# Transformer block: top-2 expert feed-forward, multi-head attention, second feed-forward

A Trainium2 kernel in raw Bass, and a series of changes to it. Each change is traced through the code, then its result is given.

The kernel works through 16 batches of 512 tokens, with separate instruction streams per engine that are ordered by hand-placed semaphores. In `ffn`, PE computes the hidden tiles, ACT, DVE and Pool process them, and the same loop prepares the next pair of batches: normalisation statistics, transposes, router logits and the top-2 combine weights. That preparation shares one PSUM bank, `p_prep`, in which PE leaves transposes and logits and in which `norm_var` and `route` keep some intermediates when they get `kept`; the others live in the SBUF buffers `moment`, `small` and `one`. Semaphores such as `stats_done`, `route_step`, `z_ready` and `tanh_ready` count upwards over the run, and `Turn.count` and `Turn.half` compute the value to wait for per batch or per pair. `attention` follows the same style, with PE issuing scores and value products while ACT takes exponentials and the other engines normalise, pack and store.

## The inputs

The reference program's inputs, by name, type and shape:

~~~text
L0_attn_x: float32 [16, 512, 128]
L0_attn_Wq: float32 [128, 128]
L0_attn_bq: float32 [128]
L0_attn_Wk: float32 [128, 128]
L0_attn_bk: float32 [128]
L0_attn_Wv: float32 [128, 128]
L0_attn_bv: float32 [128]
L0_attn_Wo: float32 [128, 128]
L0_attn_bo: float32 [128]
L0_attn_head_mask: float32 [16]
L0_ffn_gate_w: float32 [8, 128]
L0_ffn_w_gate: float32 [8, 128, 176]
L0_ffn_w_up: float32 [8, 128, 176]
L0_ffn_w_down: float32 [8, 176, 128]
L0_ffn_sw_gate: float32 [128, 352]
L0_ffn_sw_up: float32 [128, 352]
L0_ffn_sw_down: float32 [352, 128]
~~~

## The kernel

This version passes the check below. Parts that the changes do not touch are left out, as marked.

~~~python
import concourse.bass as bass
from concourse import mybir
from contextlib import ExitStack
F32 = mybir.dt.float32
F32R = mybir.dt.float32r
BF16 = mybir.dt.bfloat16
ALU = mybir.AluOpType
ACT = mybir.ActivationFunctionType
AX = mybir.AxisListType
P = 128
D = 128
E, F, FS = 8, 176, 352
ROUTED, HID = E * F, E * F + FS
TILES = -(-HID // P)
RTILES = ROUTED // P
S = 512
NT = S // P
NB = 16
HEAD = 4
PARTS = 3
HEADS, HD = 16, 8
QUAD = 4
NQ = HEADS // QUAD
COLS = 32
PRODUCTS = ((0, 0), (0, 1), (1, 0))
ROWS = P // QUAD
MAX_PARTS = 2
STEP = ROWS // HD
HALVES = ((2, 3), (0, 1))
FIRST_USES = ("x", "q", "k", "v", "x1", "q1", "k1", "m0")
X_USES = ("m1", "o3", "norm", "out", "m2", "o0", "v", "x", "m3", "o1", "q", "k", "m0", "o2")
EPS = 1e-5
TOPK_EPS = 1e-20
SCALE = 2.5
assert ROUTED % P == 0
def width(f):
    return min(P, HID - f * P)
def max_row(m):
    return m * STEP + len(PRODUCTS)
class Turn:
    def __init__(self, j, k):
        self.j, self.k, self.par = j, k, k % 2
    def count(self, per, more=0):
        const = self.k * per + more
        return const if isinstance(self.j, int) else self.j * (2 * per) + const
    def half(self, per, more=0):
        const = (self.k // 2) * per + more
        return const if isinstance(self.j, int) else self.j * per + const
    def step(self, n):
        return Turn(self.j, self.k + n)
    def of(self, dram):
        return dram[self.k] if isinstance(self.j, int) else dram[self.j * 2 + self.k]
def need(eng, sem, value):
    if isinstance(value, int) and value <= 0:
        return
    eng.wait_ge(sem, value)
# ... lines 57 to 64 left out
def every_batch(eng, batch):
    for k in range(NB):
        batch(Turn(0, k), k == 0, k == NB - 1)
def setup(nc, dram, w, feed):
    with ExitStack() as ctx:
        sb = lambda name, shape: ctx.enter_context(nc.sbuf_tensor(name, shape, F32))
        sem = lambda name: ctx.enter_context(nc.semaphore(name))
# ... lines 72 to 82 left out
        bank = ctx.enter_context(nc.psum_tensor("p_setup", [P, S], F32))
# ... lines 84 to 157 left out
        def _(dve):
# ... lines 159 to 164 left out
            for n, (_, _, full, high, low) in enumerate(splits):
                dve.wait_ge(high_done, n + 1)
                nc.vector.tensor_tensor(low, full, high.bitcast(F32), ALU.subtract).then_inc(low_done, 1)
                if n == 0:
                    dve.wait_ge(ident_loaded, 16)
# ... lines 170 to 186 left out
def normalisation(nc, dve, x_in, xn, n, x_in_loaded, stats_done, var_ready, rstd_ready, normed, xn_turned):
    V = nc.vector
    STEPS = 3
    def norm_stats(b):
        dve.wait_ge(x_in_loaded[b.par], b.half(16, 16))
        for t in range(NT):
            last = V.bn_stats(n.stats[:, t, :], x_in[b.par][:, t, :])
        last.then_inc(stats_done, 1)
    def norm_var(b):
        even_mean, even_m2, odd_mean, odd_m2 = (n.stats[:, :, i] for i in (1, 2, 4, 5))
        dve.wait_ge(stats_done, b.count(STEPS, 1))
        V.tensor_tensor(n.mean_sum[:], even_mean, odd_mean, ALU.add)
        V.tensor_tensor(n.mean_diff[:], even_mean, odd_mean, ALU.subtract)
        V.tensor_tensor(n.m2[:], even_m2, odd_m2, ALU.add).then_inc(stats_done, 1)
        dve.wait_ge(stats_done, b.count(STEPS, 2))
        V.tensor_scalar(n.mean[:], n.mean_sum[:], 0.5, None, ALU.mult)
        V.scalar_tensor_tensor(n.diff2[:], n.mean_diff[:], 0.25, n.mean_diff[:], ALU.mult, ALU.mult)
        V.tensor_scalar(n.var_within[:], n.m2[:], 1.0 / D, EPS, ALU.mult, ALU.add).then_inc(stats_done, 1)
        dve.wait_ge(stats_done, b.count(STEPS, 3))
        need(dve, rstd_ready, b.count(1))
        V.tensor_tensor(n.var_eps[:], n.diff2[:], n.var_within[:], ALU.add).then_inc(var_ready, 1)
# ... lines 208 to 215 left out
def statistics(nc, dve, x_in, n, x_in_loaded, stats_done, var_ready, applied, steps_applied):
    V = nc.vector
    STEPS = 3
    def norm_stats(b):
        dve.wait_ge(x_in_loaded[b.par], b.half(16, 16))
        for t in range(NT):
            last = V.bn_stats(n.stats[:, t, :], x_in[b.par][:, t, :])
        last.then_inc(stats_done, 1)
    def norm_var(b):
        even_mean, even_m2, odd_mean, odd_m2 = (n.stats[:, :, i] for i in (1, 2, 4, 5))
        dve.wait_ge(stats_done, b.count(STEPS, 1))
        V.tensor_tensor(n.mean_sum[:], even_mean, odd_mean, ALU.add)
        V.tensor_tensor(n.mean_diff[:], even_mean, odd_mean, ALU.subtract)
        V.tensor_tensor(n.m2[:], even_m2, odd_m2, ALU.add).then_inc(stats_done, 1)
        dve.wait_ge(stats_done, b.count(STEPS, 2))
        need(dve, applied, b.count(steps_applied))
        V.tensor_scalar(n.mean[:], n.mean_sum[:], 0.5, None, ALU.mult)
        V.scalar_tensor_tensor(n.diff2[:], n.mean_diff[:], 0.25, n.mean_diff[:], ALU.mult, ALU.mult)
        V.tensor_scalar(n.var_within[:], n.m2[:], 1.0 / D, EPS, ALU.mult, ALU.add).then_inc(stats_done, 1)
        dve.wait_ge(stats_done, b.count(STEPS, 3))
        V.tensor_tensor(n.var_eps[:], n.diff2[:], n.var_within[:], ALU.add).then_inc(var_ready, 1)
    return norm_stats, norm_var
class AttentionFront:
    NORM_STEPS = 3
    PACK_DMA = (2 * len(PRODUCTS) + MAX_PARTS) * 16
    def __init__(self, nc, ctx, w, src):
        self.nc, self.w = nc, w
        sb = lambda n, shape, dt=F32: ctx.enter_context(nc.sbuf_tensor(f"attn_{n}", shape, dt))
        sem = lambda n: ctx.enter_context(nc.semaphore(f"attn_{n}"))
# ... lines 245 to 302 left out
    def operand_high(self, act, b, o, n):
        act.wait_ge(self.x_bank_drained, n + 1)
        if not isinstance(b.j, int) or b.k > 0:
            act.wait_ge(self.packed[1 - b.par], b.step(-1).half(self.PACK_DMA, self.PACK_DMA))
        self.nc.scalar.activation(self.high[o][:], self.full[o][:], ACT.Copy).then_inc(self.high_ready[o], 1)
    def centre(self, pool, b):
        per_row = self.norm.mean[:].unsqueeze(2).to_broadcast([P, NT, D])
        pool.wait_ge(self.var_ready, b.count(1, 1))
        self.nc.gpsimd.tensor_tensor(self.centred[:], self.x_in[b.par][:], per_row, ALU.subtract)\
            .then_inc(self.norm_step, 1)
    def root(self, pool, b):
        pool.wait_ge(self.var_ready, b.count(1, 1))
        self.nc.gpsimd.tensor_tensor(self.norm.rstd[:], self.norm.var_eps[:], self.w.minus_half[:, 0:NT], ALU.pow)\
            .then_inc(self.norm_step, 1)
    def scale(self, pool, b, turned):
        per_row = self.norm.rstd[:].unsqueeze(2).to_broadcast([P, NT, D])
        pool.wait_ge(self.norm_step, b.count(self.NORM_STEPS, 2))
        need(pool, self.x_bank_filled, turned)
        self.nc.gpsimd.tensor_tensor(self.xn[:], self.centred[:], per_row, ALU.mult).then_inc(self.norm_step, 1)
    def x_rest(self, pool, b):
        pool.wait_ge(self.xt_high_ready, b.count(1, 1))
        self.nc.gpsimd.tensor_tensor(self.xt_low[:], self.xt[:], self.xt_high[:].bitcast(F32),
                                     ALU.subtract).then_inc(self.xt_low_ready, 1)
    def operand_low(self, pool, b, o):
        pool.wait_ge(self.high_ready[o], b.count(1, 1))
        self.nc.gpsimd.tensor_tensor(self.low[o][:], self.full[o][:], self.high[o][:].bitcast(F32), ALU.subtract)\
            .then_inc(self.low_ready[o], 1)
    def values(self, dve, bank, b, n):
# ... lines 331 to 336 left out
class FeedBuffers:
    def __init__(self, nc, ctx):
        sb = lambda n, shape, dt=F32: ctx.enter_context(nc.sbuf_tensor(f"feed_{n}", shape, dt))
# ... lines 340 to 346 left out
        self.moment = {n: sb(n, [P, NT2]) for n in
                       ("mean_sum", "mean_diff", "m2", "mean", "diff2", "var_within", "var_eps", "rstd", "shift")}
        self.small = {n: sb(n, [P, NT2, E]) for n in
                      ("z", "tanh", "first_ranks", "first", "z2", "is_second", "second_ranks", "second",
                       "chosen", "denominator", "exps", "inverse", "scores", "picked", "combine", "rest")}
        self.one = {n: sb(n, [P, NT2]) for n in
                    ("top", "first_rank", "top2", "second_rank", "total", "total_inv", "sum2", "sum2_eps", "sum2_inv")}
        self.combine_parts = sb("combine_parts", [P, NT2, PARTS * E], BF16)
class Feed:
    ROUTE_PARTS = (2, 3, 3, 3, 4, 3, 4, 4)
    ROUTE_STEPS = sum(ROUTE_PARTS)
    EARLY_PARTS = 4
    STATS_STEPS = 4
    def __init__(self, nc, ctx, name, w, buffers, src):
        self.nc, self.w = nc, w
        sem = lambda n: ctx.enter_context(nc.semaphore(f"{name}_{n}"))
        pair = lambda make, n, *a: [make(f"{n}{i}", *a) for i in range(2)]
        self.x_in, self.xn, self.xt = buffers.x_in, buffers.xn, buffers.xt
        self.xt_high, self.xt_low, self.stats = buffers.xt_high, buffers.xt_low, buffers.stats
        self.moment, self.small, self.one = buffers.moment, buffers.small, buffers.one
        self.combine_parts = buffers.combine_parts
        self.x_in_loaded = pair(sem, "x_in_loaded")
        self.stats_done, self.var_ready, self.rstd_ready = sem("stats_done"), sem("var_ready"), sem("rstd_ready")
        self.shift_ready = sem("shift_ready")
        self.normed, self.xn_turned, self.xt_copied = sem("normed"), sem("xn_turned"), sem("xt_copied")
        self.xt_high_ready, self.xt_low_ready = sem("xt_high_ready"), sem("xt_low_ready")
        self.logits_ready, self.z_ready, self.tanh_ready = sem("logits_ready"), sem("z_ready"), sem("tanh_ready")
        self.route_step = sem("route_step")
        self.combine_turned, self.combine_copied = sem("combine_turned"), sem("combine_copied")
        self.src_b = src.rearrange("(b p t) d -> b p t d", p=P, t=NT)
    WIDE_IN_BANK = {"z": 1, "z2": 2, "is_second": 3, "second": 4, "chosen": 5, "denominator": 6, "inverse": 3,
                    "combine": 2, "rest": 1}
    NARROW_IN_BANK = {"first_rank": 0, "second_rank": 1, "total_inv": 2, "sum2": 3, "sum2_inv": 4,
                      "mean_sum": 5, "m2": 6, "mean": 7, "var_within": 0}
    def wide(self, name, bank):
        if bank is None or name not in self.WIDE_IN_BANK:
            return self.small[name][:]
        at = self.WIDE_IN_BANK[name] * 2 * NT * E
        return bank[:, at:at + 2 * NT * E].rearrange("p (t e) -> p t e", e=E)
    def narrow(self, name, bank):
        if bank is None or name not in self.NARROW_IN_BANK:
            return (self.one[name] if name in self.one else self.moment[name])[:]
        at = 7 * 2 * NT * E + self.NARROW_IN_BANK[name] * 2 * NT
        return bank[:, at:at + 2 * NT]
    def load_in(self, sp, b):
        need(sp, self.normed, b.count(1, -1))
        sp.dma_start(self.x_in[b.par][:], b.of(self.src_b)).then_inc(self.x_in_loaded[b.par], 16)
# ... lines 394 to 409 left out
    def norm_apply(self, act, b):
        act.wait_ge(self.shift_ready, b.half(1, 1))
        need(act, self.xn_turned, b.count(1, -1))
        for t in range(NT):
            at = b.par * NT + t
            last = self.nc.scalar.activation(self.xn[b.par][:, t, :], self.x_in[b.par][:, t, :], ACT.Identity,
                                        bias=self.moment["shift"][:, at:at + 1], scale=self.moment["rstd"][:, at:at + 1])
        last.then_inc(self.normed, 1)
    def xt_copy(self, act, bank, b):
        act.wait_ge(self.xn_turned, b.count(1, 1))
        need(act, self.logits_ready, b.half(1))
        need(act, self.xt_low_ready, b.count(1, -1))
        self.nc.scalar.activation(self.xt[b.par][:], bank[:], ACT.Copy).then_inc(self.xt_copied, 1)
    def xt_split(self, act, b):
        act.wait_ge(self.xt_copied, b.count(1, 1))
        self.nc.scalar.activation(self.xt_high[b.par][:], self.xt[b.par][:], ACT.Copy).then_inc(self.xt_high_ready, 1)
    def tanh(self, act, b):
        act.wait_ge(self.z_ready, b.half(1, 1))
        self.nc.scalar.activation(self.small["tanh"][:], self.small["z"][:], ACT.Tanh, scale=0.5).then_inc(self.tanh_ready, 1)
    def rstd_duo(self, pool, b):
        pool.wait_ge(self.var_ready, b.half(1, 1))
        need(pool, self.normed, b.count(1))
        self.nc.gpsimd.tensor_tensor(self.moment["rstd"][:], self.moment["var_eps"][:], self.w.minus_half[:],
                                ALU.pow).then_inc(self.rstd_ready, 1)
    def xt_rest(self, pool, b):
        pool.wait_ge(self.xt_high_ready, b.count(1, 1))
        self.nc.gpsimd.tensor_tensor(self.xt_low[b.par][:], self.xt[b.par][:], self.xt_high[b.par][:].bitcast(F32),
                                ALU.subtract).then_inc(self.xt_low_ready, 1)
    def norm_stats(self, dve, b):
        V = self.nc.vector
        dve.wait_ge(self.x_in_loaded[b.par], b.half(16, 16))
        for t in range(NT):
            last = V.bn_stats(self.stats[:, b.par * NT + t, :], self.x_in[b.par][:, t, :])
        last.then_inc(self.stats_done, 1)
    def norm_var(self, dve, b, part, kept=None):
        V, m = self.nc.vector, lambda name: self.narrow(name, kept)
        even_mean, even_m2, odd_mean, odd_m2 = (self.stats[:, :, i] for i in (1, 2, 4, 5))
        if part == 0:
            dve.wait_ge(self.stats_done, b.half(self.STATS_STEPS, 2))
            if kept is not None:
                need(dve, self.combine_copied, b.half(1))
            V.tensor_tensor(m("mean_sum"), even_mean, odd_mean, ALU.add)
            V.tensor_tensor(m("mean_diff"), even_mean, odd_mean, ALU.subtract)
            V.tensor_tensor(m("m2"), even_m2, odd_m2, ALU.add).then_inc(self.stats_done, 1)
        if part == 1:
            dve.wait_ge(self.stats_done, b.half(self.STATS_STEPS, 3))
            need(dve, self.shift_ready, b.half(1))
            V.tensor_scalar(m("mean"), m("mean_sum"), 0.5, None, ALU.mult)
            V.scalar_tensor_tensor(m("diff2"), m("mean_diff"), 0.25, m("mean_diff"), ALU.mult, ALU.mult)
            V.tensor_scalar(m("var_within"), m("m2"), 1.0 / D, EPS, ALU.mult, ALU.add
                            ).then_inc(self.stats_done, 1)
            dve.wait_ge(self.stats_done, b.half(self.STATS_STEPS, 4))
            need(dve, self.rstd_ready, b.half(1))
            V.tensor_tensor(m("var_eps"), m("diff2"), m("var_within"), ALU.add).then_inc(self.var_ready, 1)
        if part == 2:
            dve.wait_ge(self.rstd_ready, b.half(1, 1))
            need(dve, self.normed, b.count(1))
            V.scalar_tensor_tensor(m("shift"), m("mean"), -1.0, m("rstd"), ALU.mult, ALU.mult
                                   ).then_inc(self.shift_ready, 1)
    def route(self, dve, bank, b, part, kept=None):
        V = self.nc.vector
        wide, narrow = (lambda name: self.wide(name, kept)), (lambda name: self.narrow(name, kept))
        per_token = lambda a: a.unsqueeze(2).to_broadcast([P, 2 * NT, E])
        logits = bank[:, 0:2 * NT * E].rearrange("p (t e) -> p t e", e=E)
        z, rank = wide("z"), self.w.rank[:, 0:1, :].to_broadcast([P, 2 * NT, E])
        done = [sum(self.ROUTE_PARTS[:part])]
        def step(instruction):
            instruction.then_inc(self.route_step, 1)
            done[0] += 1
            dve.wait_ge(self.route_step, b.half(self.ROUTE_STEPS, done[0]))
        if part == 0:
            dve.wait_ge(self.logits_ready, b.half(1, 1))
            need(dve, self.tanh_ready, b.half(1))
            step(V.tensor_reduce(narrow("top"), logits, AX.X, ALU.max))
            if kept is not None:
                V.tensor_tensor(z, logits, per_token(narrow("top")), ALU.subtract)
            V.tensor_tensor(self.small["z"][:], logits, per_token(narrow("top")), ALU.subtract).then_inc(self.z_ready, 1)
            dve.wait_ge(self.z_ready, b.half(1, 1))
            step(V.scalar_tensor_tensor(wide("first_ranks"), z, 0.0, rank, ALU.is_equal, ALU.mult))
        if part == 1:
            step(V.tensor_reduce(narrow("first_rank"), wide("first_ranks"), AX.X, ALU.max))
            step(V.tensor_tensor(wide("first"), rank, per_token(narrow("first_rank")), ALU.is_equal))
            step(V.scalar_tensor_tensor(wide("z2"), wide("first"), -3e38, z, ALU.mult, ALU.add))
        if part == 2:
            step(V.tensor_reduce(narrow("top2"), wide("z2"), AX.X, ALU.max))
            step(V.tensor_tensor(wide("is_second"), wide("z2"), per_token(narrow("top2")), ALU.is_equal))
            step(V.tensor_tensor(wide("second_ranks"), wide("is_second"), rank, ALU.mult))
        if part == 3:
            step(V.tensor_reduce(narrow("second_rank"), wide("second_ranks"), AX.X, ALU.max))
            step(V.tensor_tensor(wide("second"), rank, per_token(narrow("second_rank")), ALU.is_equal))
            step(V.tensor_tensor(wide("chosen"), wide("first"), wide("second"), ALU.add))
        if part == 4:
            dve.wait_ge(self.tanh_ready, b.half(1, 1))
            step(V.tensor_scalar(wide("denominator"), wide("tanh"), -1.0, 1.0, ALU.mult, ALU.add))
            step(V.reciprocal(wide("inverse"), wide("denominator")))
            step(V.scalar_tensor_tensor(wide("exps"), wide("tanh"), 1.0, wide("inverse"),
                                        ALU.add, ALU.mult))
            step(V.tensor_reduce(narrow("total"), wide("exps"), AX.X, ALU.add))
        if part == 5:
            step(V.reciprocal(narrow("total_inv"), narrow("total")))
            step(V.tensor_tensor(wide("scores"), wide("exps"), per_token(narrow("total_inv")), ALU.mult))
            step(V.tensor_tensor(wide("picked"), wide("scores"), wide("chosen"), ALU.mult))
        parts = [self.combine_parts[:, :, i * E:(i + 1) * E] for i in range(PARTS)]
        cw, rest = wide("combine"), wide("rest")
        if part == 6:
            step(V.tensor_reduce(narrow("sum2"), wide("picked"), AX.X, ALU.add))
            step(V.tensor_scalar(narrow("sum2_eps"), narrow("sum2"), TOPK_EPS, None, ALU.add))
            step(V.reciprocal(narrow("sum2_inv"), narrow("sum2_eps")))
            step(V.scalar_tensor_tensor(cw, wide("picked"), SCALE, per_token(narrow("sum2_inv")),
                                        ALU.mult, ALU.mult))
        if part == 7:
            need(dve, self.combine_turned, b.half(1))
            step(V.tensor_copy(parts[0], cw))
            step(V.tensor_tensor(rest, cw, parts[0], ALU.subtract))
            step(V.tensor_copy(parts[1], rest))
            step(V.tensor_tensor(parts[2], rest, parts[1], ALU.subtract))
def ffn(nc, name, w, feed, src, dst, front=None):
    LAG = 3
    RING = 4
    NT2 = 2 * NT
    with ExitStack() as ctx:
        sb = lambda n, shape, dt=F32: ctx.enter_context(nc.sbuf_tensor(f"{name}_{n}", shape, dt))
        pb = lambda n, shape=(P, S): ctx.enter_context(nc.psum_tensor(f"{name}_{n}", list(shape), F32))
        sem = lambda n: ctx.enter_context(nc.semaphore(f"{name}_{n}"))
        pair = lambda make, n, *a: [make(f"{n}{i}", *a) for i in range(2)]
        x_res = pair(sb, "x_res", [P, NT, D])
        x_out = pair(sb, "x_out", [P, NT, D])
        combine_t = sb("combine_t", [P, 2, S], BF16)
        silu = pair(sb, "silu", [P, S])
        gated = pair(sb, "gated", [P, S])
        hidden = [sb(f"hidden{i}", [P, S]) for i in range(RING)]
# ... lines 541 to 545 left out
        p_y = pair(pb, "p_y")
        p_prep = pb("p_prep")
        x_res_loaded, stored = pair(sem, "x_res_loaded"), pair(sem, "stored")
        zeroed = sem("zeroed")
# ... lines 550 to 556 left out
        dst_b = dst.rearrange("(b p t) d -> b p t d", p=P, t=NT)
        followed = lambda b: not (isinstance(b.j, int) and b.k >= NB - 2)
        slot = lambda turn, f: (turn.par * TILES + f) % RING
        following = [Turn(0, 0), Turn(0, 1)]
        def front_slot(b, f):
            return (b.k - (NB - 2)) * TILES + f if front and not followed(b) else None
        assert 2 * TILES % RING == 0
        block = ctx.enter_context(nc.Block())
        @block.sync
        def _(sp):
            def batch(b, first, last):
# ... lines 568 to 576 left out
                if front and last:
# ... lines 578 to 580 left out
                    front.clear_max_rows(sp, following[0])
                if not first:
                    store(b.step(-1))
            def store(b):
# ... lines 585 to 591 left out
        def _(pe):
# ... lines 593 to 596 left out
            def prep_combine(b):
                pe.wait_ge(feed.route_step, b.half(feed.ROUTE_STEPS, feed.ROUTE_STEPS))
                out = p_prep[:].bitcast(BF16)
                for t in range(NT2):
                    last = nc.tensor.transpose(out[0:PARTS * E, t * P:(t + 1) * P],
# ... lines 602 to 628 left out
            def batch(b, first, last):
                pe.wait_ge(xt_low_ready, b.count(1, 1))
                for f in range(TILES):
# ... lines 632 to 642 left out
                    if followed(b) and b.par == 0:
                        if f == 8:
                            feed.prep_transpose(pe, p_prep, b.step(2))
                        if f == 11:
                            feed.prep_transpose(pe, p_prep, b.step(3))
                    if followed(b) and b.par == 1:
                        if f == 0:
                            feed.prep_logits(pe, p_prep, b.step(1))
                        if f == 11:
                            prep_combine(b.step(1))
                    front_piece(front_slot(b, f))
            def front_piece(at):
                c, d = following
                if at == 10:
                    pe.wait_ge(combine_copied, NB // 2)
                    front.turn_x(pe, p_prep, c, 0)
                if at == 15:
                    front.project_qk(pe, p_prep, c, w.wq, 1)
                if at == 17:
                    front.project_qk(pe, p_prep, c, w.wk, 2)
                if at == 18:
                    front.project_v(pe, p_prep, 3)
                if at == 20:
                    front.turn_x(pe, p_prep, d, 4)
                if at == 25:
                    front.project_qk(pe, p_prep, d, w.wq, 5)
                if at == 26:
                    front.project_qk(pe, p_prep, d, w.wk, 6)
            pe.wait_ge(zeroed, 1)
            all_batches(pe, batch)
# ... lines 673 to 677 left out
        def _(act):
            def combine_copy(b):
                act.wait_ge(combine_turned, b.half(1, 1))
                need(act, spread_ready, b.count(1))
                nc.scalar.activation(combine_t[0:PARTS * E, :, :].rearrange("p b s -> p (b s)"),
                                     p_prep[:].bitcast(BF16)[0:PARTS * E, :], ACT.Copy).then_inc(combine_copied, 1)
            def silu_tile(b, f):
                n = width(f)
# ... lines 686 to 700 left out
            def batch(b, first, last):
                for f in range(TILES):
# ... lines 703 to 705 left out
                    if f > 0:
                        high_tile(b, f - 1)
                    elif not first:
                        high_tile(b.step(-1), TILES - 1)
                    if f == 3 and not first:
                        y_copy(b.step(-1))
                    if f == 5 and not last:
                        need(act, up_ready, b.step(1).count(TILES, -TILES))
                        feed.xt_split(act, b.step(1))
                    if followed(b) and b.par == 0:
                        if f == 6:
                            feed.norm_apply(act, b.step(2))
                        if f == 8:
                            feed.norm_apply(act, b.step(3))
                        if f == 9:
                            feed.xt_copy(act, p_prep, b.step(2))
                        if f == 12:
                            feed.xt_copy(act, p_prep, b.step(3))
                    if followed(b) and b.par == 1:
                        if f == 3:
                            feed.tanh(act, b.step(1))
                        if f == 12:
                            combine_copy(b.step(1))
                    front_piece(front_slot(b, f))
            def front_piece(at):
                c, d = following
                if at == 11:
                    front.x_copy(act, p_prep, c, 0)
                if at == 12:
                    front.x_split(act, 0)
                if at == 16:
                    front.operand(act, p_prep, c, "q", w.bq, 1)
                if at == 17:
                    front.operand_high(act, c, "q", 1)
                if at == 18:
                    front.operand(act, p_prep, c, "k", w.bk, 2)
                if at == 19:
                    front.operand_high(act, c, "k", 2)
                if at == 21:
                    front.x_copy(act, p_prep, d, 4)
                if at == 22:
                    front.x_split(act, 4)
                if at == 25:
                    front.operand(act, p_prep, d, "q", w.bq, 5)
                if at == 26:
                    front.operand_high(act, d, "q", 5)
                if at == 27:
                    front.operand(act, p_prep, d, "k", w.bk, 6)
            feed.tanh(act, Turn(0, 0))
            all_batches(act, batch)
            high_tile(Turn(0, NB - 1), TILES - 1)
# ... lines 757 to 760 left out
        def _(pool):
            def low_tile(b, f):
                n, s = width(f), slot(b, f)
                pool.wait_ge(high_ready, b.count(TILES, f + 1))
                nc.gpsimd.tensor_tensor(hid_low[s][0:n, :], hidden[s][0:n, :],
                                        hid_high[s][0:n, :].bitcast(F32), ALU.subtract).then_inc(low_ready, 1)
            def batch(b, first, last):
                for f in range(TILES):
                    if f > 0:
                        low_tile(b, f - 1)
                    elif not first:
                        low_tile(b.step(-1), TILES - 1)
                    if f == 4 and followed(b) and b.par == 0:
                        feed.rstd_duo(pool, b.step(2))
                    if f == 6 and not last:
                        feed.xt_rest(pool, b.step(1))
                    front_piece(front_slot(b, f))
            def front_piece(at):
                c, d = following
                if at == 4:
                    front.centre(pool, c)
                if at == 5:
                    front.root(pool, c)
                if at == 8:
                    front.scale(pool, c, 0)
                if at == 13:
                    front.x_rest(pool, c)
                if at == 14:
                    front.centre(pool, d)
                if at == 15:
                    front.root(pool, d)
                if at == 16:
                    front.scale(pool, d, 1)
                if at == 18:
                    front.operand_low(pool, c, "q")
                if at == 20:
                    front.operand_low(pool, c, "k")
                if at == 23:
                    front.x_rest(pool, d)
                if at == 27:
                    front.operand_low(pool, d, "q")
# ... lines 802 to 807 left out
        def _(dve):
            V = nc.vector
# ... lines 810 to 826 left out
                dve.wait_ge(x_res_loaded[b.par], b.half(16, 16))
                need(dve, stored[b.par], b.half(16))
                V.scalar_tensor_tensor(x_out[b.par][:], p_y[b.par][:].rearrange("p (t d) -> p t d", d=D), 0.5,
                                       x_res[b.par][:], ALU.mult, ALU.add).then_inc(out_ready, 1)
            def batch(b, first, last):
                for f in range(TILES):
                    if 0 < f <= RTILES:
                        weighted_tile(b, f - 1)
                    gated_tile(b, f)
                    if f == 5 and not first:
                        residual(b.step(-1))
                    if followed(b) and b.par == 0:
                        if f < 2:
                            feed.norm_stats(dve, b.step(2 + f))
                        if f in (2, 3):
                            feed.norm_var(dve, b.step(2), f - 2, p_prep)
                        if f == 5:
                            feed.norm_var(dve, b.step(2), 2, p_prep)
                    if followed(b) and b.par == 1:
                        if 2 <= f < 2 + len(feed.ROUTE_PARTS):
                            feed.route(dve, p_prep, b.step(1), f - 2, p_prep)
                    front_piece(front_slot(b, f))
            def front_piece(at):
                c, d = following
                if at == 2:
                    front_stats(c)
                if at == 3:
                    front_var(c)
                if at == 11:
                    front_stats(d)
                if at == 13:
                    front_var(d)
                if at == 19:
                    front.values(dve, p_prep, c, 3)
            if front:
                front_stats, front_var = statistics(nc, dve, front.x_in, front.norm, front.x_in_loaded,
                                                    front.stats_done, front.var_ready, front.norm_step,
                                                    front.NORM_STEPS)
            for part in range(feed.EARLY_PARTS, len(feed.ROUTE_PARTS)):
                feed.route(dve, p_prep, Turn(0, 0), part)
            all_batches(dve, batch)
            residual(Turn(0, NB - 1))
def attention(nc, w, front, feed, src, dst):
    UNITS = NQ * NT
    AHEAD = 8
    PAIRS = 2 * UNITS
    RING = 4 * QUAD
    MAX_DMA = MAX_PARTS * 16
    MAX_SPLIT = MAX_PARTS
    inv_sqrt = 1.0 / HD ** 0.5
    with ExitStack() as ctx:
        sb = lambda n, shape, dt=F32: ctx.enter_context(nc.sbuf_tensor(f"attn_{n}", shape, dt))
        pb = lambda n, shape=(P, S): ctx.enter_context(nc.psum_tensor(f"attn_{n}", list(shape), F32))
        sem = lambda n: ctx.enter_context(nc.semaphore(f"attn_{n}"))
# ... lines 881 to 906 left out
        def there(b, n=0):
            return not isinstance(b.j, int) or b.k + n < NB
        absent = {0: ("o3", "norm", "out"), NB - 2: ("x", "q", "k"), NB - 1: ("v", "x", "q", "k", "m0")}
        last_uses = len(FIRST_USES) + NB * len(X_USES) - sum(map(len, absent.values()))
# ... lines 911 to 922 left out
        def score_bank(kind, b, n):
            return p_score[place[kind, b.k, n] % len(p_score)]
# ... lines 925 to 932 left out
        def _(sp):
# ... lines 934 to 939 left out
            def batch(b, is_first, is_last):
# ... lines 941 to 948 left out
                if there(b, 1):
# ... lines 950 to 952 left out
                    front.clear_max_rows(sp, c)
                if not is_first:
                    store(a, uses(b, "out") + 1)
            end = Turn(0, NB - 1)
# ... lines 957 to 961 left out
        def _(pe):
            def score_exp(b, u, half):
                g, t = divmod(u, NT)
                n = 2 * u + half
                bank_free(pe, "exp", b, n)
                for i in range(2):
                    j = 2 * half + i
                    rows = slice(j * ROWS, (j + 1) * ROWS)
                    last = nc.tensor.matmul(score_bank("exp", b, n)[:, i, :],
                                            pack["k"][b.par][rows, g, t * P:(t + 1) * P],
                                            pack["q"][b.par][rows, g, :], start=True, stop=True,
                                            tile_position=(j * ROWS, 0))
                last.then_inc(exp_tile, 1)
            def score_max(b, u, half):
                g, t = divmod(u, NT)
                n = 2 * u + half
                bank_free(pe, "max", b, n)
                for j in HALVES[half]:
                    rows = slice(j * ROWS, (j + 1) * ROWS)
                    last = nc.tensor.matmul(score_bank("max", b, n)[:, j % 2, :],
                                            pack["q"][b.par][rows, g, t * P:(t + 1) * P],
                                            pack["k"][b.par][rows, g, :], start=True, stop=True,
                                            tile_position=(j * ROWS, 0))
                last.then_inc(max_tile, 1)
            def times_values(b, u):
                g, t = divmod(u, NT)
                pe.wait_ge(exp_ready, b.count(PAIRS, 2 * (u + 1)))
                if t == 0:
                    need(pe, o_copied, b.count(NQ, g))
                if u == 0:
                    first_batch = isinstance(b.j, int) and b.k == 0
                    pe.wait_ge(x_bank_drained, FIRST_USES.index("v") + 1 if first_batch
                               else uses(b.step(-1), "v") + 1)
                for h in range(QUAD):
                    last = nc.tensor.matmul(p_o[h * COLS:(h + 1) * COLS, :],
                                            values[b.par][:, t, g * QUAD + h, :],
                                            exps[(2 * u + h // 2) % len(exps)][:, h % 2, :], start=t == 0, stop=t == NT - 1,
                                            tile_position=(0, h * COLS))
                last.then_inc(pv_done, 1)
# ... lines 1001 to 1022 left out
                                            start=True, stop=True)
                last.then_inc(x_bank_filled, 1)
            def batch(b, is_first, is_last):
                a, c = b.step(-1), b.step(1)
                for u in range(UNITS):
                    if u % NT == 0:
                        g = u // NT
                        pe.wait_ge(max_packed[g % 2], b.count(MAX_DMA * NQ // 2, MAX_DMA * (g // 2 + 1)))
                    ahead, v = (b, u + AHEAD) if u + AHEAD < UNITS else (c, u + AHEAD - UNITS)
                    if v == 0 and there(ahead):
                        pe.wait_ge(packed[ahead.par], ahead.half(PACK_DMA, PACK_DMA))
                    for half in range(2):
                        score_exp(b, u, half)
                        if there(ahead):
                            score_max(ahead, v, half)
                        if half == 0:
                            pieces(b, u, is_first, is_last)
                        elif u > 0:
                            times_values(b, u - 1)
                        elif not is_first:
                            times_values(a, UNITS - 1)
            def pieces(b, u, is_first, is_last):
                a, c, e = b.step(-1), b.step(1), b.step(2)
                if u == 1:
                    turn_max(b, 1, uses(b, "m1"))
                if not is_first:
                    if u == 2:
                        turn_o(a, 3, uses(b, "o3"))
                    if u == 3:
                        turn_norm(uses(b, "norm"))
                    if u == 4:
# ... lines 1054 to 1074 left out
                if u == 14:
                    if is_last:
                        pe.wait_ge(feed.z_ready, 1)
                    turn_o(b, 2, uses(b, "o2"))
                if is_last:
# ... lines 1080 to 1100 left out
        def _(act):
# ... lines 1102 to 1106 left out
            def exponential(b, n):
                act.wait_ge(exp_tile, b.count(PAIRS, n + 1))
                need(act, pv_done, b.count(UNITS, (n - len(exps)) // 2 + 1))
                nc.scalar.activation(exps[n % len(exps)][:], score_bank("exp", b, n)[:], ACT.Exp, scale=inv_sqrt)\
                    .then_inc(exp_ready, 1)
            def copy_o(b, g, turned):
# ... lines 1113 to 1136 left out
            def pieces(b, u, half, is_first):
                a, c, e = b.step(-1), b.step(1), b.step(2)
                now = (u, half)
                if now == (1, 0) and not is_first:
                    copy_o(a, 3, uses(a, "o1") + 1)
                if now == (1, 1):
                    copy_max(b, 1, uses(b, "m1"))
                if now == (3, 1) and not is_first:
                    copy_ot(uses(b, "norm"))
                if now == (5, 0):
                    copy_o(b, 0, 0 if is_first else uses(a, "o2") + 1)
                if now == (5, 1):
                    copy_max(b, 2, uses(b, "m2"))
                if now == (8, 1) and there(e):
                    front.x_copy(act, p_x, e, uses(b, "x"))
                if now == (9, 0):
                    copy_o(b, 1, 0 if is_first else uses(b, "o3") + 1)
                if now == (9, 1):
                    copy_max(b, 3, uses(b, "m3"))
                if now == (10, 0) and there(e):
                    front.x_split(act, uses(b, "x"))
                if now == (11, 1) and there(e):
                    front.operand(act, p_x, e, "q", w.bq, uses(b, "q"))
                if now == (12, 0) and there(e):
                    front.operand_high(act, e, "q", uses(b, "q"))
                if now == (12, 1) and there(e):
                    front.operand(act, p_x, e, "k", w.bk, uses(b, "k"))
                if now == (13, 0):
                    copy_o(b, 2, uses(b, "o0") + 1)
                if now == (13, 1) and there(c):
                    copy_max(c, 0, uses(b, "m0"))
                if now == (14, 0) and there(e):
                    front.operand_high(act, e, "k", uses(b, "k"))
# ... lines 1170 to 1175 left out
        def _(pool):
            G = nc.gpsimd
# ... lines 1178 to 1228 left out
        def _(dve):
            V = nc.vector
# ... lines 1231 to 1279 left out
            def pieces(b, now, is_first):
                a, c, e = b.step(-1), b.step(1), b.step(2)
                if there(e):
                    if now == (2, 0):
                        norm_stats(e)
                    if now == (3, 0):
                        norm_var(e)
                if not is_first:
                    if now == (2, 1):
                        normalise(a, NQ - 1, uses(b, "o3"))
                    if now == (4, 1):
                        residual(a, uses(b, "out"))
                if now == (6, 1):
                    normalise(b, 0, uses(b, "o0"))
                if now == (7, 1) and there(c):
                    copy_values(c, uses(b, "v"))
                if now == (10, 1):
                    normalise(b, 1, uses(b, "o1"))
                if now == (14, 1):
                    normalise(b, 2, uses(b, "o2"))
# ... lines 1300 to 1306 left out
class Weights:
    def __init__(self, nc, ctx):
        sb = lambda name, shape, dt=F32: ctx.enter_context(nc.sbuf_tensor(name, shape, dt))
# ... lines 1310 to 1324 left out
def program(nc, dram, out):
    after_ffn = nc.dram_tensor("after_ffn", [NB * S, D], F32, kind="Internal").ap()
    after_attn = nc.dram_tensor("after_attn", [NB * S, D], F32, kind="Internal").ap()
# ... lines 1328 to 1339 left out
def kernel(**inputs):
# ... lines 1341 to 1362 left out
    dram = {k[3:]: nc.dram_tensor(k, a.shape, mybir.dt.from_np(a.dtype), kind="ExternalInput").ap()
            for k, a in arrays.items()}
    out = nc.dram_tensor("out", (NB, S, D), F32, kind="ExternalOutput").ap()
# ... lines 1366 to 1369 left out
~~~

## The check

Each version is built for the chip and then run in the instruction-level simulator with its race detector on. The run must end, and the outputs must be finite and agree with the reference within bounds. A version can fail by a data race (a PSUM bank conflict among them), a semaphore race, a deadlock, NaN or inf, wrong values, a read of memory that it has not written, or a refusal by the build. The simulator fills memory that was never written with NaN and refuses most reads of bytes that still belong to an earlier tile.

## Change 1, to the kernel above

This one passes the check and is taken as given; some later changes start from it.

~~~diff
--- before.py
+++ after.py
@@ -423,9 +423,9 @@
     def xt_split(self, act, b):
         act.wait_ge(self.xt_copied, b.count(1, 1))
         self.nc.scalar.activation(self.xt_high[b.par][:], self.xt[b.par][:], ACT.Copy).then_inc(self.xt_high_ready, 1)
-    def tanh(self, act, b):
+    def tanh(self, act, b, kept=None):
         act.wait_ge(self.z_ready, b.half(1, 1))
-        self.nc.scalar.activation(self.small["tanh"][:], self.small["z"][:], ACT.Tanh, scale=0.5).then_inc(self.tanh_ready, 1)
+        self.nc.scalar.activation(self.wide("tanh", kept), self.wide("z", kept), ACT.Tanh, scale=0.5).then_inc(self.tanh_ready, 1)
     def rstd_duo(self, pool, b):
         pool.wait_ge(self.var_ready, b.half(1, 1))
         need(pool, self.normed, b.count(1))
~~~

## Change 2, on top of change 1

~~~diff
--- before.py
+++ after.py
@@ -374,8 +374,7 @@
         self.route_step = sem("route_step")
         self.combine_turned, self.combine_copied = sem("combine_turned"), sem("combine_copied")
         self.src_b = src.rearrange("(b p t) d -> b p t d", p=P, t=NT)
-    WIDE_IN_BANK = {"z": 1, "z2": 2, "is_second": 3, "second": 4, "chosen": 5, "denominator": 6, "inverse": 3,
-                    "combine": 2, "rest": 1}
+    WIDE_IN_BANK = {"z": 1, "z2": 2, "is_second": 3, "second": 4, "chosen": 5, "tanh": 6, "combine": 2, "rest": 1}
     NARROW_IN_BANK = {"first_rank": 0, "second_rank": 1, "total_inv": 2, "sum2": 3, "sum2_inv": 4,
                       "mean_sum": 5, "m2": 6, "mean": 7, "var_within": 0}
     def wide(self, name, bank):
@@ -723,7 +722,7 @@
                             feed.xt_copy(act, p_prep, b.step(3))
                     if followed(b) and b.par == 1:
                         if f == 3:
-                            feed.tanh(act, b.step(1))
+                            feed.tanh(act, b.step(1), p_prep)
                         if f == 12:
                             combine_copy(b.step(1))
                     front_piece(front_slot(b, f))
~~~

The change has the in-loop `tanh` read `z` from and write `tanh` to `p_prep`, giving `tanh` slot 6 and returning `denominator` and `inverse` to `self.small`. Two things are to be checked: whether `z_ready`, raised by the write of `small["z"]`, also covers the `z` in `p_prep`, and whether the ScalarE accesses to `p_prep` stay apart from those of `route` to that bank.

With `kept` set, part 0 writes `z` to `p_prep` columns 64 to 127 and then `self.small["z"][:]`; only the second write carries `.then_inc(self.z_ready, 1)`. For `b.step(1)` with k = 1, `tanh` waits for `b.half(1, 1)` = 2, which that second write raises. VectorE's queue is strict FIFO and the bank write stands directly in front, so the wait covers the value of `z`.

`p_prep` is `[P, S]` in float32: 512 columns, 2048 bytes per partition, one bank. ACT issues `tanh` at `f == 3`, reading columns 64 to 127 and writing 384 to 447. DVE calls part `f - 2` = 1 in its own f = 3, and that part's `tensor_reduce` writes `first_rank` at column 7 * 64 = 448. This write raises only `route_step`, which `tanh` never awaits, and `route` first waits for this turn's `tanh_ready` in part 4.

The read and the write can therefore run together. The Trainium skill, "PSUM — Partial Sum Buffer", states that two engines on one bank and quadrant collide even at disjoint columns, so column distance protects nothing.

Verdict: it fails with a data race.

Result: the version failed with a data race.

~~~text
PsumBankConflict: PSUM bank conflict (core 0): Activation READ(ffn1_p_prep) and the earlier DVE WRITE(ffn1_p_prep) both use PSUM bank 7, partitions 0-31, and nothing orders them: the earlier instruction is DVE instruction #107 and engine Activation is only synchronized with DVE instructions through #105. Two engines may not access one 2048-byte PSUM bank within the same 32-partition quadrant at the same time, reads included and whether or not their bytes overlap (here partitions 0-127 on DVE and 0-127 on Activation): the bank is one single-ported RAM per partition and the hardware does not arbitrate. On trn2 the NEFF runs to completion and NRT reports TRAINIUM_NC_ERROR_TYPE_PSUM_COLLISION (NRT_EXEC_COMPLETED_WITH_ERR, code 1004), a colliding read can return corrupted data and a colliding Activation or DVE write is mostly dropped; measured for every pairing of a PE write, an Activation read or write and a DVE read or write in one block, clean across quadrants and across banks. Order the two with a semaphore wait, or put them on different banks. (neuron-cc's scheduler fences such pairs, in a pass concourse does not run; Tile serializes the accesses to each PSUM bank.)
[cut]
~~~

## Change 3, to the kernel above

~~~diff
--- before.py
+++ after.py
@@ -839,12 +839,12 @@
                         if f < 2:
                             feed.norm_stats(dve, b.step(2 + f))
                         if f in (2, 3):
-                            feed.norm_var(dve, b.step(2), f - 2, p_prep)
+                            feed.norm_var(dve, b.step(2), f - 2)
                         if f == 5:
-                            feed.norm_var(dve, b.step(2), 2, p_prep)
+                            feed.norm_var(dve, b.step(2), 2)
                     if followed(b) and b.par == 1:
                         if 2 <= f < 2 + len(feed.ROUTE_PARTS):
-                            feed.route(dve, p_prep, b.step(1), f - 2, p_prep)
+                            feed.route(dve, p_prep, b.step(1), f - 2)
                     front_piece(front_slot(b, f))
             def front_piece(at):
                 c, d = following
~~~

The change stops passing `p_prep` as `kept` to `norm_var` and `route`, so their intermediates live in `moment`, `small` and `one`. Two things are to be checked: whether `norm_var` part 0 is ordered correctly without the `combine_copied` wait, and whether every intermediate in those SBUF buffers is written before it is read and read by all engines before it is overwritten.

Without `kept`, part 0 reads `self.stats` and writes `mean_sum`, `mean_diff` and `m2` in `moment`; `combine_copy` reads `p_prep`. The two share no bytes and no bank. The skipped wait reached other engines through `var_ready`, `rstd_ready` and `shift_ready` into `norm_apply`, an ACT step at `f == 6`. It stands behind `combine_copy` of the previous pair, and the Trainium skill, "PSUM — Partial Sum Buffer", calls ScalarE's queue strict FIFO. PE's next writes to `p_prep`, the transposes from `f == 8`, take the `xn` that `norm_apply` writes. Part 0 needs no `combine_copied`.

For Turn(0, 2), part 0 waits for `stats_done` 6, part 1 for 7, 8 and `shift_ready` 1, so the moments up to `var_within` are written before use and the previous pair's were read. `var_eps`, `rstd` and `shift` are read behind `var_ready` 2, `rstd_ready` 2 and `shift_ready` 2. `var_eps` waits for `rstd_ready` 1, `rstd` and `shift` for `normed` 2, so Pool and ACT have read the old values.

In `route`, every `step` waits for its own `route_step`, 26 per pair, which orders the DVE-only buffers. ACT reads `small["z"]` behind `z_ready` 2, and part 0 awaits `tanh_ready` 1 before rewriting it; `small["tanh"]` is read behind `tanh_ready` 2 and rewritten only behind `z_ready`, raised after the previous pair's part 4. Each buffer keeps its order.

Verdict: it passes the check.

Result: the version passed the check.

## Change 4, on top of change 1

~~~diff
--- before.py
+++ after.py
@@ -374,8 +374,7 @@
         self.route_step = sem("route_step")
         self.combine_turned, self.combine_copied = sem("combine_turned"), sem("combine_copied")
         self.src_b = src.rearrange("(b p t) d -> b p t d", p=P, t=NT)
-    WIDE_IN_BANK = {"z": 1, "z2": 2, "is_second": 3, "second": 4, "chosen": 5, "denominator": 6, "inverse": 3,
-                    "combine": 2, "rest": 1}
+    WIDE_IN_BANK = {"z": 1, "z2": 2, "is_second": 3, "second": 4, "chosen": 5, "tanh": 6, "combine": 2, "rest": 1}
     NARROW_IN_BANK = {"first_rank": 0, "second_rank": 1, "total_inv": 2, "sum2": 3, "sum2_inv": 4,
                       "mean_sum": 5, "m2": 6, "mean": 7, "var_within": 0}
     def wide(self, name, bank):
@@ -481,9 +480,7 @@
             dve.wait_ge(self.logits_ready, b.half(1, 1))
             need(dve, self.tanh_ready, b.half(1))
             step(V.tensor_reduce(narrow("top"), logits, AX.X, ALU.max))
-            if kept is not None:
-                V.tensor_tensor(z, logits, per_token(narrow("top")), ALU.subtract)
-            V.tensor_tensor(self.small["z"][:], logits, per_token(narrow("top")), ALU.subtract).then_inc(self.z_ready, 1)
+            V.tensor_tensor(z, logits, per_token(narrow("top")), ALU.subtract).then_inc(self.z_ready, 1)
             dve.wait_ge(self.z_ready, b.half(1, 1))
             step(V.scalar_tensor_tensor(wide("first_ranks"), z, 0.0, rank, ALU.is_equal, ALU.mult))
         if part == 1:
@@ -723,7 +720,7 @@
                             feed.xt_copy(act, p_prep, b.step(3))
                     if followed(b) and b.par == 1:
                         if f == 3:
-                            feed.tanh(act, b.step(1))
+                            feed.tanh(act, b.step(1), p_prep)
                         if f == 12:
                             combine_copy(b.step(1))
                     front_piece(front_slot(b, f))
~~~

The change puts `tanh` in slot 6 of `p_prep`, returns `denominator` and `inverse` to `self.small`, and leaves one write of `z`, which raises `z_ready`. Two things are to be checked: whether each `tanh` call, `Turn(0, 0)` included, reads `z` where its `route` wrote it, and whether ScalarE accesses to `p_prep` stay apart from those of `route` to that bank.

In the loop `route` and `tanh` both receive `p_prep`, so `wide("z")` is columns 64 to 127 for writer and reader alike. The single write raises `z_ready` to 2 for Turn(0, 2), and `tanh` waits for `b.half(1, 1)` = 2. The printed calls for `Turn(0, 0)`, `feed.tanh(act, Turn(0, 0))` and the route parts from `EARLY_PARTS`, pass no `kept`; there `wide` gives `small["z"]` and `small["tanh"]`. Values and places agree.

The in-loop `tanh` is now an ACT read of columns 64 to 127 and an ACT write of columns 384 to 447. All 512 float32 columns of `p_prep` make one 2048-byte bank. Once `z_ready` is 2, DVE finishes part 0 and at f = 3 enters part 1, whose `tensor_reduce` writes `first_rank` into columns 448 to 455. Its step waits for `route_step` alone; this turn's `tanh_ready` is first awaited in part 4. On the other side, `tanh` awaits no `route_step`.

ACT at `f == 3` can thus read the bank while DVE writes it. The Trainium skill, "PSUM — Partial Sum Buffer", makes that a collision on a shared bank and quadrant, whichever bytes are touched.

Verdict: it fails with a data race.

Result: the version failed with a data race.

~~~text
PsumBankConflict: PSUM bank conflict (core 0): Activation READ(ffn1_p_prep) and the earlier DVE WRITE(ffn1_p_prep) both use PSUM bank 7, partitions 0-31, and nothing orders them: the earlier instruction is DVE instruction #106 and engine Activation is only synchronized with DVE instructions through #104. Two engines may not access one 2048-byte PSUM bank within the same 32-partition quadrant at the same time, reads included and whether or not their bytes overlap (here partitions 0-127 on DVE and 0-127 on Activation): the bank is one single-ported RAM per partition and the hardware does not arbitrate. On trn2 the NEFF runs to completion and NRT reports TRAINIUM_NC_ERROR_TYPE_PSUM_COLLISION (NRT_EXEC_COMPLETED_WITH_ERR, code 1004), a colliding read can return corrupted data and a colliding Activation or DVE write is mostly dropped; measured for every pairing of a PE write, an Activation read or write and a DVE read or write in one block, clean across quadrants and across banks. Order the two with a semaphore wait, or put them on different banks. (neuron-cc's scheduler fences such pairs, in a pass concourse does not run; Tile serializes the accesses to each PSUM bank.)
[cut]
~~~
